# A change to a kernel

A Trainium2 kernel in raw Bass. Each change is traced through the code before it is run; then its result is given, and at the end why.

## The inputs

From the reference program:

~~~python
kernel_name = 'mk_decoder_preln_d1_seqx_r8_3be545'
~~~

The reference program's inputs, by name, type and shape:

~~~text
x: float32 [4, 256, 256]
itok_BxS_13_99985: int32 [4, 256]
ctx_2048: float32 [4, 256, 256]
L0_attn_W_attn: float32 [256, 768]
L0_attn_W_proj: float32 [256, 256]
L0_attn_lambda_q1: float32 [256]
L0_attn_lambda_k1: float32 [256]
L0_attn_lambda_q2: float32 [256]
L0_attn_lambda_k2: float32 [256]
L0_ffn_router_w: float32 [256, 8]
L0_ffn_w1: float32 [8, 256, 1024]
L0_ffn_w2: float32 [8, 512, 256]
L0_ffn_w_gate: float32 [256, 1024]
L0_ffn_w_up: float32 [256, 1024]
L0_ffn_w_down: float32 [1024, 256]
~~~

## The kernel

This version passes the check below. Parts that the changes do not touch are left out, as marked.

~~~python
from contextlib import ExitStack
import numpy as np
import concourse.bass as bass
from concourse import mybir
F32 = mybir.dt.float32
BF16 = mybir.dt.bfloat16
I32 = mybir.dt.int32
U32 = mybir.dt.uint32
ALU = mybir.AluOpType
ACT = mybir.ActivationFunctionType
AXX = mybir.AxisListType.X
P = 128
B, S, D = 4, 256, 256
T = B * S
TT = T // P
TB = S // P
HALF = T // 2
TH = HALF // P
KD = D // P
H = 16
HD = D // H
HP = 32
Q4 = 4
NQ = H // Q4
LAMBDA_INIT = 0.2
SCALE = float(HD // 2) ** -0.5
EPS = 1e-5
Q_PARTS = (0, 0, 1, 0, 2, 1)
K_PARTS = (0, 1, 0, 2, 0, 1)
NT = len(Q_PARTS)
KS_ROWS = NT * HD
KA_ROWS = KS_ROWS + 3
XE = 4
VOCAB = 12500
PER_X = VOCAB // XE
E = 8
INTER = 512
SHARED = 1024
NM = (T * 2 + E * (P - 1)) // P
MAGIC = float(0x5F3759DF)
S_IN_SLOT = (3, 3, 3, 3, 3, 1, 0, 0)
def decoder_layer(nc, x, ids, ctxT, w_qk, w_v, w_proj, lam_vecs, router_w, w1, w2, w_gate, w_up, w_down,
                  ident_c, sel_c, coef_c, iota_c, before_c, tiles_c, out):
    with ExitStack() as ctx:
        def sb(name, shape, dt=F32):
            return ctx.enter_context(nc.sbuf_tensor(name, shape, dt))
        def sem(name):
            return ctx.enter_context(nc.semaphore(name))
# ... lines 49 to 54 left out
        pre = sb("pre", [P, 6144])
        wqk = pre[:, 0:1024].rearrange("p (k n) -> p k n", k=KD)
        wv = pre[:, 1024:1536].rearrange("p (k n) -> p k n", k=KD)
        wp = pre[:, 1536:2560].rearrange("p (q n) -> p q n", q=NQ)
        fq = pre[:, 2560:3584].rearrange("p (s t) -> p s t", s=2)
        tq = pre[:, 3584:4608].rearrange("p (s t) -> p s t", s=2)
        idf = pre[:, 4608:5632]
        wsg = pre[:, 0:4096].rearrange("p (o k f) -> p o k f", o=2, k=KD)
        wsd = pre[:, 4096:6144].rearrange("p (k n) -> p k n", k=SHARED // P)
        ident = sb("ident", [P, P])
        sel = sb("sel", [P, P])
        coefc = sb("coefc", [P, 2])
        lamv = sb("lamv", [P, 4, D])
        lam = sb("lam", [P, 8])
        coef = sb("coef", [P, 1])
        big = sb("big", [P, 24576])
        qst = big[:, 0:8192].bitcast(BF16).rearrange("p (h t) -> p h t", h=H)
        kst = big[:, 8192:16384].bitcast(BF16).rearrange("p (h t) -> p h t", h=H)
        vall = big[:, 16384:18432].rearrange("p (t h d) -> p t h d", t=TT, h=H)
        vaug = big[:, 18432:19456].rearrange("p (t h d) -> p t h d", t=TB, h=H)
        pt = big[:, 19456:21504].rearrange("p (s n) -> p s n", s=2)
        osb = big[:, 21504:22528].rearrange("p (q t) -> p q t", q=NQ)
        onm = big[:, 22528:23552].rearrange("p (q t) -> p q t", q=NQ)
        rcp = big[:, 23552:23808]
        mid = sb("mid", [P, 6144])
        parts = mid[:, :].bitcast(BF16).rearrange("p (w j b t) -> p w j b t", w=2, j=3, b=2)
        rmax = sb("rmax", [P, TB, H])
        nmf = sb("nmf", [2 * H, 2, P])
        nmp = sb("nmp", [2 * H, 3, P], BF16)
# ... lines 84 to 93 left out
        before = sb("before", [P, P])
        beforeb = sb("beforeb", [P, P], BF16)
        onesb = sb("onesb", [P, P], BF16)
        tiles = sb("tiles", [1, NM, E - 1])
# ... lines 98 to 112 left out
        iota = sb("iota", [P, E])
# ... lines 114 to 123 left out
        ps_s = [ctx.enter_context(nc.psum_tensor(f"ps_s{i}", [P, 512], F32)) for i in range(2)]
        ps_t = [ctx.enter_context(nc.psum_tensor(f"ps_t{i}", [P, 1024], F32)) for i in range(2)]
        ps_o = ctx.enter_context(nc.psum_tensor("ps_o", [P, 512], F32))
        ps_m = ctx.enter_context(nc.psum_tensor("ps_m", [P, 512], F32))
        qk_dram = nc.dram_tensor("qk_parts", (2, 3, KD, P, T), BF16, kind="Internal").ap()
        xp_dram = nc.dram_tensor("routed_rows", (NM * P, D), F32, kind="Internal").ap()
        yp_dram = nc.dram_tensor("routed_out", (NM * P, D), F32, kind="Internal").ap()
        mx_dram = nc.dram_tensor("mx_parts", (3, TB, H, P), BF16, kind="Internal").ap()
        ld_x = [sem(f"ld_x{i}") for i in range(2)]
        ld_c = sem("ld_c")
# ... lines 134 to 152 left out
        qk_m = sem("qk_m")
        qk_l = sem("qk_l")
# ... lines 155 to 157 left out
        v_sb = sem("v_sb")
        s_ready = sem("s_ready")
        s_used = sem("s_used")
        rm_T = sem("rm_T")
        nm_ready = sem("nm_ready")
        aug_out = sem("aug_out")
        aug_in = sem("aug_in")
        t_ready = sem("t_ready")
        p_ready = sem("p_ready")
        pv_done = sem("pv_done")
        o_evac = sem("o_evac")
        bc_ready = sem("bc_ready")
        m_used = sem("m_used")
        on_ready = sem("on_ready")
        pr_ready = sem("pr_ready")
        vaug_ok = sem("vaug_ok")
        x1_ok = sem("x1_ok")
# ... lines 175 to 219 left out
        FS, FB = SHARED // P, INTER // P
        block = ctx.enter_context(nc.Block())
        class Steps:
            def __init__(self, eng, s):
                self.eng, self.s, self.n, self.off = eng, s, 0, None
            def done(self, ins):
                self.n += 1
                ins.then_inc(self.s, 1)
            def wait(self):
                self.eng.wait_ge(self.s, self.n if self.off is None else self.off + self.n)
        @block.sync
        def _(sp):
            for hf in range(2):
                sp.dma_start(xs[:, hf * TH:(hf + 1) * TH, :], x_rows[:, hf * TH:(hf + 1) * TH, :]).then_inc(ld_x[hf], 16)
            sp.dma_start(lamv[:], lam_vecs.partition_broadcast(P)).then_inc(ld_c, 16)
            sp.dma_start(coefc[:], coef_c).then_inc(ld_c, 16)
            sp.dma_start(iota[:], iota_c).then_inc(ld_c, 16)
            sp.dma_start(before[:], before_c).then_inc(ld_lt, 16)
            sp.dma_start(tiles[:], tiles_c).then_inc(ld_lt, 16)
            sp.dma_start(sel[:], sel_c).then_inc(ld_c, 16)
            sp.dma_start(wp[:], w_proj).then_inc(ld_wp, 16)
            sp.dma_start(idb, ids.partition_broadcast(P)).then_inc(ld_ids, 16)
            sp.dma_start(rw[:], router_w.rearrange("(k p) e -> p k e", p=P)).then_inc(ld_rw, 16)
# ... lines 243 to 261 left out
            def aug(b):
                sp.wait_ge(nm_ready, b + 1)
                sp.dma_start(mx_dram.rearrange("j t h n -> (t h) j n"), nmp[:, :, :]).then_inc(aug_out, 16)
                sp.wait_ge(aug_out, 16 * b + 16)
                for tt in range(TB):
                    sp.dma_start(qst[KS_ROWS:KA_ROWS, :, bass.ds(b * S + tt * P, P)],
                                 mx_dram[:, tt, :, :]).then_inc(aug_in, 16)
            aug(0)
            with sp.Fori(1, B) as b:
                aug(b)
            sp.wait_ge(pr_ready, B + 1)
            sp.wait_ge(mask_ok, 1)
            for o, w in enumerate((w_gate, w_up)):
                sp.dma_start(wsg[:, o, :, :], w.rearrange("(k p) f -> p k f", p=P)).then_inc(ld_ws, 16)
# ... lines 276 to 279 left out
            def load_rows(i, par):
                sp.wait_ge(xT_ps, i + 1)
                sp.dma_start(xt[:, par, :], xp_dram[bass.ds(i * P, P), :]).then_inc(ld_xt[par], 16)
# ... lines 283 to 326 left out
            def vcopy(b, src):
                pool.wait_ge(pv_done, 8 * b + 2)
                pool.tensor_copy(vaug[:, :, :, 0:HD], src).then_inc(vaug_ok, 1)
# ... lines 330 to 348 left out
            def store_rows(i, par):
                pool.wait_ge(my_sb, i + 3)
                pool.dma_start(yp_dram[bass.ds(i * P, P), :], ysb[:, par, :]).then_inc(y_out[par], 16)
# ... lines 352 to 363 left out
        def _(act):
# ... lines 365 to 371 left out
            def evac_hT(stage, hf, banks):
                for k in range(KD):
                    n = 4 * stage + 2 * hf + k + 1
                    act.wait_ge(hT_ps, n)
                    act.activation(hT[:, k, hf * HALF:(hf + 1) * HALF], banks[k], ACT.Copy).then_inc(hT_sb, 1)
# ... lines 377 to 389 left out
            def batch(b):
                for i in range(8):
                    act.wait_ge(t_ready, 8 * b + i + 1)
                    act.wait_ge(pv_done, 8 * b + i + 1)
                    act.activation(pt[:, i % 2, :], ps_t[i % 2][:], ACT.Exp).then_inc(p_ready, 1)
                    if (i % 2 == 0 and i > 0) or i == 7:
                        q = i // 2 - 1 if i < 7 else NQ - 1
                        act.wait_ge(pv_done, 8 * b + 2 * q + 4)
                        act.wait_ge(on_ready, 4 * b + q + 1)
                        act.activation(osb[:, q, :], ps_o[:, 0:S], ACT.Copy).then_inc(o_evac, 1)
            with act.Fori(0, B) as b:
                batch(b)
            LB = (ps_o[:], ps_m[:])
            for hf in range(2):
# ... lines 404 to 414 left out
            def shared_act(hf):
                for f in range(FS):
                    m = FS * hf + f
                    act.wait_ge(gu_ps, m + 1)
                    if m >= 2:
                        act.wait_ge(ga_ok, m - 1)
                    act.activation(sg[:, m % 2, :], ps_t[m % 2][:, 0:512], ACT.Silu).then_inc(gu_sg, 1)
            def tile_in(i, par):
                act.wait_ge(xT_ps, i + 3)
                act.wait_ge(mu_ps, i + 1)
                act.activation(xtT[:, par, :], ps_o[:, 0:D], ACT.Copy).then_inc(xT_sb, 1)
            def tile_silu(i, par):
                act.wait_ge(mg_ps, i + 1)
                act.wait_ge(ma_ok, i + 1)
                act.activation(msg[:, par, :], ps_t[par][:, 0:INTER], ACT.Silu).then_inc(m_sg, 1)
            def tile_turn(i, par):
                act.wait_ge(at_ps, i + 3)
                act.wait_ge(my_ps, i + 1)
                act.activation(maT[:, par, :], ps_m[:], ACT.Copy).then_inc(at_sb, 1)
# ... lines 434 to 445 left out
        def _(dve):
            mine = Steps(dve, dve_step)
            dve.sem_inc(s_used, 2)
            dve.sem_inc(on_ready, NQ)
            def layernorm(stage, hf, arrived):
                t0 = hf * TH
                for t in range(t0, t0 + TH):
                    arrived(t)
                    mine.done(dve.bn_stats(st6[:, t, :], xs[:, t, :]))
                mine.wait()
                for t in range(t0, t0 + TH):
                    mine.done(dve.bn_aggr(mv[:, t, :], st6[:, t, :]))
                mine.wait()
                ts = slice(t0, t0 + TH)
                var, half, y, a, c = (nw[:, i, ts] for i in range(5))
                mine.done(dve.tensor_scalar(var, mv[:, ts, 1], EPS, None, ALU.add))
                mine.wait()
                mine.done(dve.tensor_scalar(half.bitcast(I32), var.bitcast(I32), 1, None, ALU.logical_shift_right))
                mine.wait()
                mine.done(dve.tensor_scalar(y.bitcast(I32), half.bitcast(I32), -1.0, MAGIC, ALU.mult, ALU.add))
                mine.wait()
                for _ in range(4):
                    mine.done(dve.tensor_tensor(a, y, y, ALU.mult))
                    mine.wait()
                    mine.done(dve.scalar_tensor_tensor(out=c, in0=a, scalar=-0.5, in1=var, op0=ALU.mult, op1=ALU.mult))
                    mine.wait()
                    mine.done(dve.scalar_tensor_tensor(out=y, in0=c, scalar=1.5, in1=y, op0=ALU.add, op1=ALU.mult))
                    mine.wait()
                for t in range(t0, t0 + TH):
                    dve.tensor_scalar(hn[:, t, :], xs[:, t, :], mv[:, t, 0:1], nw[:, 2, t:t + 1],
                                      ALU.subtract, ALU.mult).then_inc(h_ready, 1)
            layernorm(0, 0, lambda t: dve.wait_ge(ld_x[0], 16))
            dve.wait_ge(ld_c, 64)
            for i in range(2):
                dve.tensor_tensor_reduce(lamv[:, 2 * i, :], lamv[:, 2 * i, :], lamv[:, 2 * i + 1, :], 1.0, 0.0,
                                         ALU.mult, ALU.add, lam[:, i:i + 1]).then_inc(lam_dot, 1)
            dve.wait_ge(lam_exp, 1)
            mine.done(dve.tensor_tensor(lam[:, 4:5], lam[:, 2:3], lam[:, 3:4], ALU.subtract))
            mine.wait()
            mine.done(dve.tensor_scalar(lam[:, 5:6], lam[:, 4:5], LAMBDA_INIT, None, ALU.add))
            mine.wait()
            dve.tensor_scalar(coef[:], coefc[:, 1:2], lam[:, 5:6], coefc[:, 0:1], ALU.mult, ALU.add).then_inc(coef_ok, 1)
            layernorm(0, 1, lambda t: dve.wait_ge(ld_x[1], 16))
            for hf in range(2):
                for n in range(4 * hf, 4 * hf + 4):
                    w, blk = (n % 4) // 2, n % 2
                    dve.wait_ge(qk_f, n + 1)
                    dve.wait_ge(qk_h, n + 1)
                    if n >= 2:
                        dve.wait_ge(qk_l, n - 1)
                        dve.wait_ge(qk_m, n - 1)
                    dve.tensor_tensor(tq[:, n % 2, :], fq[:, n % 2, :], parts[:, w, 0, blk, hf * HALF:(hf + 1) * HALF],
                                      ALU.subtract).then_inc(qk_t, 1)
                    dve.wait_ge(qk_m, n + 1)
                    dve.tensor_tensor(parts[:, w, 2, blk, hf * HALF:(hf + 1) * HALF], tq[:, n % 2, :], parts[:, w, 1, blk, hf * HALF:(hf + 1) * HALF],
                                      ALU.subtract).then_inc(qk_l, 1)
                for i, bank in enumerate((ps_o, ps_m)):
                    t = hf * TH + 2 * i
                    dve.wait_ge(v_ps, 2 * hf + i + 1)
                    dve.tensor_copy(vall[:, t:t + 2, :, :],
                                    bank[:].rearrange("p (t h d) -> p t h d", t=2, h=H)).then_inc(v_sb, 1)
            def score_max(n, h):
                dve.wait_ge(s_ready, n + 1)
                dve.tensor_reduce(rmax[:, :, h:h + 1], ps_s[h % 2][:].rearrange("p (t s) -> p t s", t=TB),
                                  AXX, ALU.max).then_inc(s_used, 1)
            def minus_max(b):
                dve.wait_ge(rm_T, b + 1)
                if not isinstance(b, int) or b > 0:
                    dve.wait_ge(aug_in, 32 * b)
                dve.tensor_scalar(nmf[:, 0, :], ps_m[0:2 * H, 0:P], -1.0, None, ALU.mult).then_inc(m_used, 1)
                dve.wait_ge(m_used, M_BEFORE(b, 3) + 1)
                mine.done(dve.tensor_copy(nmp[:, 0, :], nmf[:, 0, :]))
                mine.wait()
                mine.done(dve.tensor_tensor(nmf[:, 1, :], nmf[:, 0, :], nmp[:, 0, :], ALU.subtract))
                mine.wait()
                mine.done(dve.tensor_copy(nmp[:, 1, :], nmf[:, 1, :]))
                mine.wait()
                dve.tensor_tensor(nmp[:, 2, :], nmf[:, 1, :], nmp[:, 1, :], ALU.subtract).then_inc(nm_ready, 1)
            def normalise(b, q):
                dve.wait_ge(bc_ready, 4 * b + q + 1)
                mine.done(dve.reciprocal(rcp, ps_m[:, 0:S]))
                mine.wait()
                if q == 0:
                    dve.wait_ge(pr_ready, b + 1)
                dve.tensor_tensor(onm[:, q, :], osb[:, q, :], rcp, ALU.mult).then_inc(on_ready, 1)
            def M_BEFORE(b, k):
                return 0
            dve.sem_inc(pr_ready, 1)
            for h in range(H):
                score_max(h, h)
            dve.wait_ge(rm_T, 1)
            def minus_max_all(b, base):
                dve.wait_ge(rm_T, b + 1)
                if not (isinstance(b, int) and b == 0):
                    dve.wait_ge(aug_in, 32 * b)
                mine.done(dve.tensor_scalar(nmf[:, 0, :], ps_m[0:2 * H, 0:P], -1.0, None, ALU.mult))
                mine.wait()
                mine.done(dve.tensor_copy(nmp[:, 0, :], nmf[:, 0, :]))
                mine.wait()
                mine.done(dve.tensor_tensor(nmf[:, 1, :], nmf[:, 0, :], nmp[:, 0, :], ALU.subtract))
                mine.wait()
                mine.done(dve.tensor_copy(nmp[:, 1, :], nmf[:, 1, :]))
                mine.wait()
                dve.tensor_tensor(nmp[:, 2, :], nmf[:, 1, :], nmp[:, 1, :], ALU.subtract).then_inc(nm_ready, 1)
            minus_max_all(0, 0)
            def batch(b, more, tok):
                h = 0
                for i in range(8):
                    if more:
                        for _ in range(S_IN_SLOT[i]):
                            score_max(16 * b + 16 + h, h)
                            h += 1
                    if i in (3, 5, 7):
                        normalise(b, (i - 3) // 2)
                    if i == 6 and more:
                        minus_max_all(b + 1, None)
                normalise(b, NQ - 1)
                dve.wait_ge(pr_ready, b + 2)
                dve.scalar_tensor_tensor(out=tok, in0=ps_m[:], scalar=1.0 - LAMBDA_INIT, in1=tok,
                                         op0=ALU.mult, op1=ALU.add).then_inc(x1_ok, 1)
            PER = NQ + 4
            n0 = mine.n
            xflat = xs[:, :, :].rearrange("p t d -> p (t d)")
            with dve.Fori(0, B - 1) as b:
                mine.off = b * PER
                batch(b, True, xflat[:, bass.ds(b * (TB * D), TB * D)])
            assert mine.n == n0 + PER
            mine.off, mine.n = None, n0 + (B - 1) * PER
            batch(B - 1, False, xflat[:, (B - 1) * TB * D:B * TB * D])
            for hf in range(2):
                layernorm(1, hf, lambda t: dve.wait_ge(x1_ok, B))
            for hf in range(2):
                for n in range(8 * hf, 8 * hf + 8):
                    dve.wait_ge(xp_sg, n + 1)
# ... lines 580 to 611 left out
            def shared_mult(hf, fs):
                for f in fs:
                    m = FS * hf + f
                    dve.wait_ge(gu_sg, m + 1)
                    if hf == 1:
                        dve.wait_ge(gy_ps, TH)
                    dve.tensor_tensor(aT[:, f, :], ps_t[m % 2][:, 512:1024], sg[:, m % 2, :], ALU.mult).then_inc(ga_ok, 1)
            def shared_add(hf):
                for t in range(hf * TH, hf * TH + TH):
                    dve.wait_ge(gy_ps, t + 1)
                    dve.tensor_tensor(xs[:, t, :], ps_s[t % 2][:, 0:D], xs[:, t, :], ALU.add).then_inc(gy_ok, 1)
# ... lines 623 to 654 left out
            def tile_mult(i, par):
                dve.wait_ge(m_sg, i + 1)
                dve.wait_ge(mu_ps, i + 3)
                dve.wait_ge(at_ps, i + 1)
                dve.tensor_tensor(ma[:, par, :], ps_t[par][:, 512:1024], msg[:, par, :], ALU.mult).then_inc(ma_ok, 1)
            def tile_out(i, par, stored):
                dve.wait_ge(my_ps, i + 3)
                if stored is not None:
                    dve.wait_ge(y_out[par], stored)
                dve.tensor_copy(ysb[:, par, :], ps_s[par][:, 0:D]).then_inc(my_sb, 1)
# ... lines 665 to 695 left out
        def _(pe):
            def transposes(stage, hf, banks):
                for k in range(KD):
                    pe.wait_ge(h_ready, 8 * stage + TH * (hf + 1))
                    n = 4 * stage + 2 * hf + k
                    if n >= 2:
                        pe.wait_ge(hT_sb, n - 1)
                    for t in range(TH):
                        last = pe.transpose(banks[k][:, t * P:(t + 1) * P], hn[:, hf * TH + t, k * P:(k + 1) * P], ident[:])
                    last.then_inc(hT_ps, 1)
# ... lines 706 to 734 left out
            def scores(n, h, rows, keys):
                pe.wait_ge(s_used, n + 1)
                for tt in range(TB):
                    last = pe.matmul(ps_s[h % 2][:, tt * S:(tt + 1) * S], rows(h, tt), keys(h), start=True, stop=True)
                last.then_inc(s_ready, 1)
            def rows_of(b):
                return (lambda h, tt: qst[0:KS_ROWS, h, bass.ds(b * S + tt * P, P)],
                        lambda h: kst[0:KS_ROWS, h, bass.ds(b * S, S)])
            def max_rows(b):
                pe.wait_ge(s_used, 16 * b + 18)
                pe.transpose(ps_m[0:2 * H, 0:P], rmax[:, :, :].rearrange("p t h -> p (t h)"), ident[:]).then_inc(rm_T, 1)
            def batch(b, more):
                def exps_in(i):
                    q, st = i // 2, i % 2
                    pe.wait_ge(p_ready, 8 * b + i + 1)
                    for j in range(Q4):
                        h = Q4 * q + j
                        last = pe.matmul(ps_t[i % 2][:, j * S:(j + 1) * S], kst[0:KA_ROWS, h, bass.ds(b * S + st * P, P)],
                                         qst[0:KA_ROWS, h, bass.ds(b * S, S)], start=True, stop=True)
                    last.then_inc(t_ready, 1)
                def values(i):
                    q, st = i // 2, i % 2
                    pe.wait_ge(p_ready, 8 * b + i + 3)
                    if st == 0:
                        pe.wait_ge(o_evac, 4 * b + q + 1)
                    for j in range(Q4):
                        h = Q4 * q + j
                        last = pe.matmul(ps_o[HP * j:HP * (j + 1), 0:S], vaug[:, st, h, :], pt[:, i % 2, j * S:(j + 1) * S],
                                         start=(st == 0), stop=(st == TB - 1))
                    last.then_inc(pv_done, 1)
                def sums(q):
                    pe.wait_ge(o_evac, 4 * b + q + 2)
                    if q > 0:
                        pe.wait_ge(on_ready, 4 * b + q + 4)
                    if q == 2 and more:
                        pe.wait_ge(nm_ready, b + 2)
                    pe.matmul(ps_m[:, 0:S], sel[:], osb[:, q, :], start=True, stop=True).then_inc(bc_ready, 1)
                pe.wait_ge(aug_in, 32 * b + 32)
                pe.wait_ge(vaug_ok, b + 1)
                exps_in(0)
                h = 0
                for i in range(8):
                    if i < 7:
                        exps_in(i + 1)
                    if more:
                        rows, keys = rows_of(b + 1)
                        for _ in range(S_IN_SLOT[i]):
                            scores(16 * b + 16 + h, h, rows, keys)
                            h += 1
                    values(i)
                    if i in (3, 5, 7):
                        sums((i - 3) // 2)
                    if i == 6 and more:
                        pe.wait_ge(on_ready, 4 * b + 6)
                        max_rows(b + 1)
                sums(NQ - 1)
                pe.wait_ge(on_ready, 4 * b + 8)
                for tt in range(TB):
                    for q in range(NQ):
                        last = pe.matmul(ps_m[:, tt * D:(tt + 1) * D], onm[:, q, tt * P:(tt + 1) * P], wp[:, q, :],
                                         start=(q == 0), stop=(q == NQ - 1))
                last.then_inc(pr_ready, 1)
                pe.wait_ge(x1_ok, b + 1)
            pe.wait_ge(qk_in[0], 192)
            rows, keys = rows_of(0)
            for h in range(H):
                scores(h, h, lambda h, tt: qst[0:KS_ROWS, h, tt * P:(tt + 1) * P], lambda h: kst[0:KS_ROWS, h, 0:S])
            pe.wait_ge(v_sb, 4)
            max_rows(0)
            pe.wait_ge(qk_in[1], 192)
            pe.wait_ge(qk_h, 8)
            pe.wait_ge(s_const, 2)
            pe.wait_ge(ld_wp, 16)
            pe.wait_ge(ld_c, 64)
            pe.wait_ge(nm_ready, 1)
            with pe.Fori(0, B - 1) as b:
                batch(b, True)
            batch(B - 1, False)
            for hf in range(2):
                transposes(1, hf, (ps_o, ps_m))
            pe.wait_ge(ld_ct, 16)
# ... lines 816 to 846 left out
            def shared_up(hf, fs):
                tok = slice(hf * HALF, (hf + 1) * HALF)
                for f in fs:
                    m = FS * hf + f
                    if m >= 2:
                        pe.wait_ge(ga_ok, m - 1)
                    for o in range(2):
                        for k in range(KD):
                            last = pe.matmul(ps_t[m % 2][:, o * 512:(o + 1) * 512], wsg[:, o, k, f * P:(f + 1) * P],
                                             hT[:, k, tok], start=(k == 0), stop=(k == KD - 1))
                    last.then_inc(gu_ps, 1)
            def shared_down(hf):
                pe.wait_ge(ga_ok, FS * (hf + 1))
                for t in range(TH):
                    tt = hf * TH + t
                    if t >= 2:
                        pe.wait_ge((gy_ok, fin_ok)[hf], tt - 1)
                    for f in range(FS):
                        last = pe.matmul(ps_s[tt % 2][:, 0:D], aT[:, f, t * P:(t + 1) * P], wsd[:, f, :],
                                         start=(f == 0), stop=(f == FS - 1))
                    last.then_inc(gy_ps, 1)
# ... lines 868 to 885 left out
            def expert_of(i):
                return pe.value_load(eid[0:1, bass.ds(i, 1)], min_val=0, max_val=E - 1)
            def turn_rows(i, par, loads):
                pe.wait_ge(ld_xt[par], loads)
                pe.wait_ge(xT_sb, i) if not isinstance(i, int) or i > 0 else None
                for k in range(KD):
                    last = pe.transpose(ps_o[:, k * P:(k + 1) * P], xt[:, par, k * P:(k + 1) * P], ident[:])
                last.then_inc(xT_ps, 1)
            def up(i, par):
                e = expert_of(i)
                pe.wait_ge(xT_sb, i + 1)
                pe.wait_ge(ma_ok, i + 1)
                for o, done in ((0, mg_ps), (1, mu_ps)):
                    for k in range(KD):
                        last = pe.matmul(ps_t[par][:, o * 512:(o + 1) * 512], xtT[:, par, k * P:(k + 1) * P],
                                         big[:, bass.ds(e * W1S + (2 * k + o) * INTER, INTER)],
                                         start=(k == 0), stop=(k == KD - 1))
                    last.then_inc(done, 1)
            def turn_hidden(i, par):
                pe.wait_ge(ma_ok, i + 3)
                pe.wait_ge(at_sb, i) if not isinstance(i, int) or i > 0 else None
                for f in range(FB):
                    last = pe.transpose(ps_m[:, f * P:(f + 1) * P], ma[:, par, f * P:(f + 1) * P], ident[:])
                last.then_inc(at_ps, 1)
            def down(i, par):
                e = expert_of(i)
                pe.wait_ge(at_sb, i + 1)
                pe.wait_ge(my_sb, i + 1)
                for f in range(FB):
                    last = pe.matmul(ps_s[par][:, 0:D], maT[:, par, f * P:(f + 1) * P],
                                     big[:, bass.ds(e * W2S + W2O + f * D, D)], start=(f == 0), stop=(f == FB - 1))
                last.then_inc(my_ps, 1)
# ... lines 918 to 935 left out
def _consts():
    p = np.arange(P)
    ident = np.eye(P, dtype=np.float32)
    sel = (p[:, None] == (p[None, :] // HP) * HP + HD).astype(np.float32)
    first = (p % HD) < HD // 2
    coef = np.stack([np.where(first, SCALE, 0.0), np.where(first, 0.0, -SCALE)], axis=1).astype(np.float32)
    iota = np.tile(np.arange(E, dtype=np.float32), (P, 1))
    before = (p[:, None] < p[None, :]).astype(np.float32)
    tiles = np.repeat(np.arange(NM, dtype=np.float32)[:, None], E - 1, axis=1)[None]
    return {"ident": ident, "sel": sel, "coef": coef, "iota": iota, "before": before, "tiles": tiles}
def kernel(x, itok_BxS_13_99985, ctx_2048, L0_attn_W_attn, L0_attn_W_proj, L0_attn_lambda_q1, L0_attn_lambda_k1,
           L0_attn_lambda_q2, L0_attn_lambda_k2, L0_ffn_router_w, L0_ffn_w1, L0_ffn_w2, L0_ffn_w_gate, L0_ffn_w_up,
           L0_ffn_w_down):
    import concourse.bacc as _bacc
    from concourse.bass_utils import run_bass_kernel_spmd as _run
    C = D // 2
    w = np.asarray(L0_attn_W_attn)
    q1, k1, q2, k2 = (w[:, i * C:(i + 1) * C].reshape(D, H, HD // 2) for i in range(4))
    wq = np.concatenate([q1, q2], axis=2).reshape(D, D)
    wk = np.concatenate([k1, k2], axis=2).reshape(D, D)
    wqk = np.concatenate([wq, wk], axis=1).reshape(KD, P, 2 * D).transpose(1, 0, 2)
    wv = w[:, 4 * C:].reshape(KD, P, D).transpose(1, 0, 2)
    wp = np.zeros((NQ, Q4, HP, D), np.float32)
    wp[:, :, :HD, :] = np.asarray(L0_attn_W_proj).reshape(NQ, Q4, HD, D)
    wp = wp.reshape(NQ, P, D).transpose(1, 0, 2)
    ctxT = np.asarray(ctx_2048).transpose(2, 0, 1).reshape(KD, P, XE, D).transpose(1, 2, 0, 3)
    lam_vecs = np.stack([np.asarray(L0_attn_lambda_q1), np.asarray(L0_attn_lambda_k1),
                         np.asarray(L0_attn_lambda_q2), np.asarray(L0_attn_lambda_k2)])
    c = _consts()
    arrays = {
        "x": x, "ids": np.asarray(itok_BxS_13_99985).reshape(T), "ctxT": ctxT, "w_qk": wqk, "w_v": wv, "w_proj": wp,
        "lam_vecs": lam_vecs, "router_w": L0_ffn_router_w, "w1": L0_ffn_w1, "w2": L0_ffn_w2,
        "w_gate": L0_ffn_w_gate, "w_up": L0_ffn_w_up, "w_down": L0_ffn_w_down,
        "ident_c": c["ident"], "sel_c": c["sel"], "coef_c": c["coef"], "iota_c": c["iota"],
        "before_c": c["before"], "tiles_c": c["tiles"],
    }
    nc = _bacc.Bacc("TRN2", target_bir_lowering=False, num_devices=1)
    feeds, args = {}, []
    for name, a in arrays.items():
        a = np.ascontiguousarray(a)
        feeds[f"in_{name}"] = a
        args.append(nc.dram_tensor(f"in_{name}", a.shape, mybir.dt.from_np(a.dtype), kind="ExternalInput").ap())
    args.append(nc.dram_tensor("out_0", (B, S, D), F32, kind="ExternalOutput").ap())
    decoder_layer(nc, *args)
    r = _run(nc, [feeds], core_ids=[0])
    return r.results[0]["out_0"]
~~~

## The check

Each version is built for the chip and then run in the instruction-level simulator with its race detector on. The run must end, and the outputs must be finite and agree with the reference within bounds. A version can fail by a data race, a semaphore race, a deadlock, NaN or inf, wrong values, a read of memory that it has not written, or a refusal by the build. The simulator fills memory that was never written with NaN and refuses most reads of bytes that still belong to an earlier tile.

## Change 1, to the kernel above

~~~diff
--- before.py
+++ after.py
@@ -38,9 +38,10 @@
 SHARED = 1024
 NM = (T * 2 + E * (P - 1)) // P
 MAGIC = float(0x5F3759DF)
-S_IN_SLOT = (3, 3, 3, 3, 3, 1, 0, 0)
+HEADS_IN_SLOT = (2, 2, 1, 1, 2, 1, 1, 1)
+HEADS_AT_END = (3, 2)
 def decoder_layer(nc, x, ids, ctxT, w_qk, w_v, w_proj, lam_vecs, router_w, w1, w2, w_gate, w_up, w_down,
-                  ident_c, sel_c, coef_c, iota_c, before_c, tiles_c, out):
+                  ident_c, coef_c, iota_c, before_c, tiles_c, out):
     with ExitStack() as ctx:
         def sb(name, shape, dt=F32):
             return ctx.enter_context(nc.sbuf_tensor(name, shape, dt))
@@ -55,14 +56,13 @@
         pre = sb("pre", [P, 6144])
         wqk = pre[:, 0:1024].rearrange("p (k n) -> p k n", k=KD)
         wv = pre[:, 1024:1536].rearrange("p (k n) -> p k n", k=KD)
-        wp = pre[:, 1536:2560].rearrange("p (q n) -> p q n", q=NQ)
+        wp = pre[:, 1536:2048].rearrange("p (k n) -> p k n", k=KD)
         fq = pre[:, 2560:3584].rearrange("p (s t) -> p s t", s=2)
         tq = pre[:, 3584:4608].rearrange("p (s t) -> p s t", s=2)
         idf = pre[:, 4608:5632]
         wsg = pre[:, 0:4096].rearrange("p (o k f) -> p o k f", o=2, k=KD)
         wsd = pre[:, 4096:6144].rearrange("p (k n) -> p k n", k=SHARED // P)
         ident = sb("ident", [P, P])
-        sel = sb("sel", [P, P])
         coefc = sb("coefc", [P, 2])
         lamv = sb("lamv", [P, 4, D])
         lam = sb("lam", [P, 8])
@@ -74,8 +74,9 @@
         vaug = big[:, 18432:19456].rearrange("p (t h d) -> p t h d", t=TB, h=H)
         pt = big[:, 19456:21504].rearrange("p (s n) -> p s n", s=2)
         osb = big[:, 21504:22528].rearrange("p (q t) -> p q t", q=NQ)
-        onm = big[:, 22528:23552].rearrange("p (q t) -> p q t", q=NQ)
-        rcp = big[:, 23552:23808]
+        onn = big[:, 22528:23040].rearrange("p (t h d) -> p t h d", t=TB, h=H)
+        onT = big[:, 23040:23552].rearrange("p (t k n) -> p t k n", t=TB, k=KD)
+        rcp = sb("rcp", [P, TB, Q4])
         mid = sb("mid", [P, 6144])
         parts = mid[:, :].bitcast(BF16).rearrange("p (w j b t) -> p w j b t", w=2, j=3, b=2)
         rmax = sb("rmax", [P, TB, H])
@@ -166,8 +167,10 @@
         p_ready = sem("p_ready")
         pv_done = sem("pv_done")
         o_evac = sem("o_evac")
-        bc_ready = sem("bc_ready")
-        m_used = sem("m_used")
+        ot_ready = sem("ot_ready")
+        bt_ready = sem("bt_ready")
+        onT_ok = sem("onT_ok")
+        nm_read = sem("nm_read")
         on_ready = sem("on_ready")
         pr_ready = sem("pr_ready")
         vaug_ok = sem("vaug_ok")
@@ -236,7 +239,6 @@
             sp.dma_start(iota[:], iota_c).then_inc(ld_c, 16)
             sp.dma_start(before[:], before_c).then_inc(ld_lt, 16)
             sp.dma_start(tiles[:], tiles_c).then_inc(ld_lt, 16)
-            sp.dma_start(sel[:], sel_c).then_inc(ld_c, 16)
             sp.dma_start(wp[:], w_proj).then_inc(ld_wp, 16)
             sp.dma_start(idb, ids.partition_broadcast(P)).then_inc(ld_ids, 16)
             sp.dma_start(rw[:], router_w.rearrange("(k p) e -> p k e", p=P)).then_inc(ld_rw, 16)
@@ -266,10 +268,11 @@
                 for tt in range(TB):
                     sp.dma_start(qst[KS_ROWS:KA_ROWS, :, bass.ds(b * S + tt * P, P)],
                                  mx_dram[:, tt, :, :]).then_inc(aug_in, 16)
-            aug(0)
-            with sp.Fori(1, B) as b:
+            for b in range(B):
+                if b > 0:
+                    sp.wait_ge(aug_in, 32 * b)
                 aug(b)
-            sp.wait_ge(pr_ready, B + 1)
+            sp.wait_ge(x1_ok, B + 1)
             sp.wait_ge(mask_ok, 1)
             for o, w in enumerate((w_gate, w_up)):
                 sp.dma_start(wsg[:, o, :, :], w.rearrange("(k p) f -> p k f", p=P)).then_inc(ld_ws, 16)
@@ -395,8 +398,10 @@
                     if (i % 2 == 0 and i > 0) or i == 7:
                         q = i // 2 - 1 if i < 7 else NQ - 1
                         act.wait_ge(pv_done, 8 * b + 2 * q + 4)
-                        act.wait_ge(on_ready, 4 * b + q + 1)
+                        act.wait_ge(ot_ready, 4 * b + q + 1)
                         act.activation(osb[:, q, :], ps_o[:, 0:S], ACT.Copy).then_inc(o_evac, 1)
+                act.wait_ge(bt_ready, b + 2)
+                act.activation(onT.rearrange("p t k n -> p (t k n)"), ps_m[:], ACT.Copy).then_inc(onT_ok, 1)
             with act.Fori(0, B) as b:
                 batch(b)
             LB = (ps_o[:], ps_m[:])
@@ -446,7 +451,6 @@
         def _(dve):
             mine = Steps(dve, dve_step)
             dve.sem_inc(s_used, 2)
-            dve.sem_inc(on_ready, NQ)
             def layernorm(stage, hf, arrived):
                 t0 = hf * TH
                 for t in range(t0, t0 + TH):
@@ -464,7 +468,7 @@
                 mine.wait()
                 mine.done(dve.tensor_scalar(y.bitcast(I32), half.bitcast(I32), -1.0, MAGIC, ALU.mult, ALU.add))
                 mine.wait()
-                for _ in range(4):
+                for _ in range(3):
                     mine.done(dve.tensor_tensor(a, y, y, ALU.mult))
                     mine.wait()
                     mine.done(dve.scalar_tensor_tensor(out=c, in0=a, scalar=-0.5, in1=var, op0=ALU.mult, op1=ALU.mult))
@@ -475,7 +479,7 @@
                     dve.tensor_scalar(hn[:, t, :], xs[:, t, :], mv[:, t, 0:1], nw[:, 2, t:t + 1],
                                       ALU.subtract, ALU.mult).then_inc(h_ready, 1)
             layernorm(0, 0, lambda t: dve.wait_ge(ld_x[0], 16))
-            dve.wait_ge(ld_c, 64)
+            dve.wait_ge(ld_c, 48)
             for i in range(2):
                 dve.tensor_tensor_reduce(lamv[:, 2 * i, :], lamv[:, 2 * i, :], lamv[:, 2 * i + 1, :], 1.0, 0.0,
                                          ALU.mult, ALU.add, lam[:, i:i + 1]).then_inc(lam_dot, 1)
@@ -486,6 +490,12 @@
             mine.wait()
             dve.tensor_scalar(coef[:], coefc[:, 1:2], lam[:, 5:6], coefc[:, 0:1], ALU.mult, ALU.add).then_inc(coef_ok, 1)
             layernorm(0, 1, lambda t: dve.wait_ge(ld_x[1], 16))
+            def third_part(n):
+                hf, w, blk = n // 4, (n % 4) // 2, n % 2
+                tok = slice(hf * HALF, (hf + 1) * HALF)
+                dve.wait_ge(qk_m, n + 1)
+                dve.tensor_tensor(parts[:, w, 2, blk, tok], tq[:, n % 2, :], parts[:, w, 1, blk, tok],
+                                  ALU.subtract).then_inc(qk_l, 1)
             for hf in range(2):
                 for n in range(4 * hf, 4 * hf + 4):
                     w, blk = (n % 4) // 2, n % 2
@@ -496,9 +506,9 @@
                         dve.wait_ge(qk_m, n - 1)
                     dve.tensor_tensor(tq[:, n % 2, :], fq[:, n % 2, :], parts[:, w, 0, blk, hf * HALF:(hf + 1) * HALF],
                                       ALU.subtract).then_inc(qk_t, 1)
-                    dve.wait_ge(qk_m, n + 1)
-                    dve.tensor_tensor(parts[:, w, 2, blk, hf * HALF:(hf + 1) * HALF], tq[:, n % 2, :], parts[:, w, 1, blk, hf * HALF:(hf + 1) * HALF],
-                                      ALU.subtract).then_inc(qk_l, 1)
+                    if n % 4:
+                        third_part(n - 1)
+                third_part(4 * hf + 3)
                 for i, bank in enumerate((ps_o, ps_m)):
                     t = hf * TH + 2 * i
                     dve.wait_ge(v_ps, 2 * hf + i + 1)
@@ -510,10 +520,10 @@
                                   AXX, ALU.max).then_inc(s_used, 1)
             def minus_max(b):
                 dve.wait_ge(rm_T, b + 1)
-                if not isinstance(b, int) or b > 0:
-                    dve.wait_ge(aug_in, 32 * b)
-                dve.tensor_scalar(nmf[:, 0, :], ps_m[0:2 * H, 0:P], -1.0, None, ALU.mult).then_inc(m_used, 1)
-                dve.wait_ge(m_used, M_BEFORE(b, 3) + 1)
+                if not (isinstance(b, int) and b == 0):
+                    dve.wait_ge(aug_out, 16 * b)
+                dve.tensor_scalar(nmf[:, 0, :], ps_m[0:2 * H, 0:P], -1.0, None, ALU.mult).then_inc(nm_read, 1)
+                dve.wait_ge(nm_read, b + 1)
                 mine.done(dve.tensor_copy(nmp[:, 0, :], nmf[:, 0, :]))
                 mine.wait()
                 mine.done(dve.tensor_tensor(nmf[:, 1, :], nmf[:, 0, :], nmp[:, 0, :], ALU.subtract))
@@ -522,58 +532,50 @@
                 mine.wait()
                 dve.tensor_tensor(nmp[:, 2, :], nmf[:, 1, :], nmp[:, 1, :], ALU.subtract).then_inc(nm_ready, 1)
             def normalise(b, q):
-                dve.wait_ge(bc_ready, 4 * b + q + 1)
-                mine.done(dve.reciprocal(rcp, ps_m[:, 0:S]))
+                dve.wait_ge(ot_ready, 4 * b + q + 5)
+                quad = ps_m[:, 0:TB * P].rearrange("p (t j c) -> p t j c", t=TB, j=Q4)
+                mine.done(dve.reciprocal(rcp[:], quad[:, :, :, HD]))
                 mine.wait()
                 if q == 0:
-                    dve.wait_ge(pr_ready, b + 1)
-                dve.tensor_tensor(onm[:, q, :], osb[:, q, :], rcp, ALU.mult).then_inc(on_ready, 1)
-            def M_BEFORE(b, k):
-                return 0
-            dve.sem_inc(pr_ready, 1)
-            for h in range(H):
-                score_max(h, h)
-            dve.wait_ge(rm_T, 1)
-            def minus_max_all(b, base):
-                dve.wait_ge(rm_T, b + 1)
-                if not (isinstance(b, int) and b == 0):
-                    dve.wait_ge(aug_in, 32 * b)
-                mine.done(dve.tensor_scalar(nmf[:, 0, :], ps_m[0:2 * H, 0:P], -1.0, None, ALU.mult))
-                mine.wait()
-                mine.done(dve.tensor_copy(nmp[:, 0, :], nmf[:, 0, :]))
-                mine.wait()
-                mine.done(dve.tensor_tensor(nmf[:, 1, :], nmf[:, 0, :], nmp[:, 0, :], ALU.subtract))
-                mine.wait()
-                mine.done(dve.tensor_copy(nmp[:, 1, :], nmf[:, 1, :]))
-                mine.wait()
-                dve.tensor_tensor(nmp[:, 2, :], nmf[:, 1, :], nmp[:, 1, :], ALU.subtract).then_inc(nm_ready, 1)
-            minus_max_all(0, 0)
+                    dve.wait_ge(bt_ready, b + 1)
+                dve.tensor_tensor(onn[:, :, Q4 * q:Q4 * (q + 1), :], quad[:, :, :, 0:HD],
+                                  rcp[:].unsqueeze(3).broadcast_to([P, TB, Q4, HD]), ALU.mult).then_inc(on_ready, 1)
+            dve.sem_inc(x1_ok, 1)
+            for b in range(2):
+                for h in range(H):
+                    score_max(H * b + h, h)
+                minus_max(b)
             def batch(b, more, tok):
-                h = 0
+                heads = iter(range(H))
+                def maxima(n):
+                    if more:
+                        for _ in range(n):
+                            h = next(heads)
+                            score_max(H * b + 2 * H + h, h)
                 for i in range(8):
-                    if more:
-                        for _ in range(S_IN_SLOT[i]):
-                            score_max(16 * b + 16 + h, h)
-                            h += 1
+                    maxima(HEADS_IN_SLOT[i])
                     if i in (3, 5, 7):
                         normalise(b, (i - 3) // 2)
-                    if i == 6 and more:
-                        minus_max_all(b + 1, None)
+                maxima(0)
                 normalise(b, NQ - 1)
-                dve.wait_ge(pr_ready, b + 2)
+                for n in HEADS_AT_END:
+                    maxima(n)
+                dve.wait_ge(pr_ready, b + 1)
                 dve.scalar_tensor_tensor(out=tok, in0=ps_m[:], scalar=1.0 - LAMBDA_INIT, in1=tok,
                                          op0=ALU.mult, op1=ALU.add).then_inc(x1_ok, 1)
-            PER = NQ + 4
-            n0 = mine.n
+                if more:
+                    minus_max(b + 2)
             xflat = xs[:, :, :].rearrange("p t d -> p (t d)")
-            with dve.Fori(0, B - 1) as b:
-                mine.off = b * PER
-                batch(b, True, xflat[:, bass.ds(b * (TB * D), TB * D)])
-            assert mine.n == n0 + PER
-            mine.off, mine.n = None, n0 + (B - 1) * PER
-            batch(B - 1, False, xflat[:, (B - 1) * TB * D:B * TB * D])
-            for hf in range(2):
-                layernorm(1, hf, lambda t: dve.wait_ge(x1_ok, B))
+            for first, more in ((0, True), (2, False)):
+                per = NQ + (3 if more else 0)
+                n0 = mine.n
+                with dve.Fori(first, first + 2) as b:
+                    mine.off = (b - first) * per
+                    batch(b, more, xflat[:, bass.ds(b * (TB * D), TB * D)])
+                assert mine.n == n0 + per
+                mine.off, mine.n = None, n0 + 2 * per
+            for hf in range(2):
+                layernorm(1, hf, lambda t: dve.wait_ge(x1_ok, B + 1))
             for hf in range(2):
                 for n in range(8 * hf, 8 * hf + 8):
                     dve.wait_ge(xp_sg, n + 1)
@@ -741,9 +743,17 @@
                 return (lambda h, tt: qst[0:KS_ROWS, h, bass.ds(b * S + tt * P, P)],
                         lambda h: kst[0:KS_ROWS, h, bass.ds(b * S, S)])
             def max_rows(b):
-                pe.wait_ge(s_used, 16 * b + 18)
+                pe.wait_ge(s_used, H * b + H + 2)
                 pe.transpose(ps_m[0:2 * H, 0:P], rmax[:, :, :].rearrange("p t h -> p (t h)"), ident[:]).then_inc(rm_T, 1)
             def batch(b, more):
+                heads = iter(range(H))
+                if more:
+                    rows, keys = rows_of(b + 2)
+                def maxima(n):
+                    if more:
+                        for _ in range(n):
+                            h = next(heads)
+                            scores(H * b + 2 * H + h, h, rows, keys)
                 def exps_in(i):
                     q, st = i // 2, i % 2
                     pe.wait_ge(p_ready, 8 * b + i + 1)
@@ -762,54 +772,64 @@
                         last = pe.matmul(ps_o[HP * j:HP * (j + 1), 0:S], vaug[:, st, h, :], pt[:, i % 2, j * S:(j + 1) * S],
                                          start=(st == 0), stop=(st == TB - 1))
                     last.then_inc(pv_done, 1)
-                def sums(q):
+                def turn_quad(q):
                     pe.wait_ge(o_evac, 4 * b + q + 2)
-                    if q > 0:
-                        pe.wait_ge(on_ready, 4 * b + q + 4)
-                    if q == 2 and more:
-                        pe.wait_ge(nm_ready, b + 2)
-                    pe.matmul(ps_m[:, 0:S], sel[:], osb[:, q, :], start=True, stop=True).then_inc(bc_ready, 1)
+                    if q == 0:
+                        pe.wait_ge(x1_ok, b + 1)
+                        pe.wait_ge(nm_read, b + 2 if more else B)
+                    else:
+                        pe.wait_ge(on_ready, 4 * b + q)
+                    for tt in range(TB):
+                        last = pe.transpose(ps_m[:, tt * P:(tt + 1) * P], osb[:, q, tt * P:(tt + 1) * P], ident[:])
+                    last.then_inc(ot_ready, 1)
                 pe.wait_ge(aug_in, 32 * b + 32)
                 pe.wait_ge(vaug_ok, b + 1)
                 exps_in(0)
-                h = 0
                 for i in range(8):
                     if i < 7:
                         exps_in(i + 1)
-                    if more:
-                        rows, keys = rows_of(b + 1)
-                        for _ in range(S_IN_SLOT[i]):
-                            scores(16 * b + 16 + h, h, rows, keys)
-                            h += 1
+                    maxima(HEADS_IN_SLOT[i])
                     values(i)
                     if i in (3, 5, 7):
-                        sums((i - 3) // 2)
-                    if i == 6 and more:
-                        pe.wait_ge(on_ready, 4 * b + 6)
-                        max_rows(b + 1)
-                sums(NQ - 1)
-                pe.wait_ge(on_ready, 4 * b + 8)
+                        turn_quad((i - 3) // 2)
+                turn_quad(NQ - 1)
+                maxima(HEADS_AT_END[0])
+                pe.wait_ge(on_ready, 4 * b + 4)
                 for tt in range(TB):
-                    for q in range(NQ):
-                        last = pe.matmul(ps_m[:, tt * D:(tt + 1) * D], onm[:, q, tt * P:(tt + 1) * P], wp[:, q, :],
-                                         start=(q == 0), stop=(q == NQ - 1))
+                    rows_n = onn[:, tt, :, :].rearrange("p h d -> p (h d)")
+                    for k in range(KD):
+                        last = pe.transpose(ps_m[:, (KD * tt + k) * P:(KD * tt + k + 1) * P], rows_n[:, k * P:(k + 1) * P],
+                                            ident[:])
+                last.then_inc(bt_ready, 1)
+                maxima(HEADS_AT_END[1])
+                pe.wait_ge(onT_ok, b + 1)
+                for tt in range(TB):
+                    for k in range(KD):
+                        last = pe.matmul(ps_m[:, tt * D:(tt + 1) * D], onT[:, tt, k, :], wp[:, k, :],
+                                         start=(k == 0), stop=(k == KD - 1))
                 last.then_inc(pr_ready, 1)
-                pe.wait_ge(x1_ok, b + 1)
+                if more:
+                    pe.wait_ge(x1_ok, b + 2)
+                    max_rows(b + 2)
+            pe.sem_inc(ot_ready, NQ)
+            pe.sem_inc(bt_ready, 1)
             pe.wait_ge(qk_in[0], 192)
-            rows, keys = rows_of(0)
-            for h in range(H):
-                scores(h, h, lambda h, tt: qst[0:KS_ROWS, h, tt * P:(tt + 1) * P], lambda h: kst[0:KS_ROWS, h, 0:S])
-            pe.wait_ge(v_sb, 4)
-            max_rows(0)
+            for b in range(2):
+                for h in range(H):
+                    scores(H * b + h, h, lambda h, tt: qst[0:KS_ROWS, h, b * S + tt * P:b * S + (tt + 1) * P],
+                           lambda h: kst[0:KS_ROWS, h, b * S:(b + 1) * S])
+                if b == 0:
+                    pe.wait_ge(v_sb, 4)
+                else:
+                    pe.wait_ge(nm_read, 1)
+                max_rows(b)
             pe.wait_ge(qk_in[1], 192)
             pe.wait_ge(qk_h, 8)
             pe.wait_ge(s_const, 2)
             pe.wait_ge(ld_wp, 16)
-            pe.wait_ge(ld_c, 64)
-            pe.wait_ge(nm_ready, 1)
-            with pe.Fori(0, B - 1) as b:
-                batch(b, True)
-            batch(B - 1, False)
+            for first, more in ((0, True), (2, False)):
+                with pe.Fori(first, first + 2) as b:
+                    batch(b, more)
             for hf in range(2):
                 transposes(1, hf, (ps_o, ps_m))
             pe.wait_ge(ld_ct, 16)
@@ -936,13 +956,12 @@
 def _consts():
     p = np.arange(P)
     ident = np.eye(P, dtype=np.float32)
-    sel = (p[:, None] == (p[None, :] // HP) * HP + HD).astype(np.float32)
     first = (p % HD) < HD // 2
     coef = np.stack([np.where(first, SCALE, 0.0), np.where(first, 0.0, -SCALE)], axis=1).astype(np.float32)
     iota = np.tile(np.arange(E, dtype=np.float32), (P, 1))
     before = (p[:, None] < p[None, :]).astype(np.float32)
     tiles = np.repeat(np.arange(NM, dtype=np.float32)[:, None], E - 1, axis=1)[None]
-    return {"ident": ident, "sel": sel, "coef": coef, "iota": iota, "before": before, "tiles": tiles}
+    return {"ident": ident, "coef": coef, "iota": iota, "before": before, "tiles": tiles}
 def kernel(x, itok_BxS_13_99985, ctx_2048, L0_attn_W_attn, L0_attn_W_proj, L0_attn_lambda_q1, L0_attn_lambda_k1,
            L0_attn_lambda_q2, L0_attn_lambda_k2, L0_ffn_router_w, L0_ffn_w1, L0_ffn_w2, L0_ffn_w_gate, L0_ffn_w_up,
            L0_ffn_w_down):
@@ -955,9 +974,7 @@
     wk = np.concatenate([k1, k2], axis=2).reshape(D, D)
     wqk = np.concatenate([wq, wk], axis=1).reshape(KD, P, 2 * D).transpose(1, 0, 2)
     wv = w[:, 4 * C:].reshape(KD, P, D).transpose(1, 0, 2)
-    wp = np.zeros((NQ, Q4, HP, D), np.float32)
-    wp[:, :, :HD, :] = np.asarray(L0_attn_W_proj).reshape(NQ, Q4, HD, D)
-    wp = wp.reshape(NQ, P, D).transpose(1, 0, 2)
+    wp = np.asarray(L0_attn_W_proj).reshape(KD, P, D).transpose(1, 0, 2)
     ctxT = np.asarray(ctx_2048).transpose(2, 0, 1).reshape(KD, P, XE, D).transpose(1, 2, 0, 3)
     lam_vecs = np.stack([np.asarray(L0_attn_lambda_q1), np.asarray(L0_attn_lambda_k1),
                          np.asarray(L0_attn_lambda_q2), np.asarray(L0_attn_lambda_k2)])
@@ -966,7 +983,7 @@
         "x": x, "ids": np.asarray(itok_BxS_13_99985).reshape(T), "ctxT": ctxT, "w_qk": wqk, "w_v": wv, "w_proj": wp,
         "lam_vecs": lam_vecs, "router_w": L0_ffn_router_w, "w1": L0_ffn_w1, "w2": L0_ffn_w2,
         "w_gate": L0_ffn_w_gate, "w_up": L0_ffn_w_up, "w_down": L0_ffn_w_down,
-        "ident_c": c["ident"], "sel_c": c["sel"], "coef_c": c["coef"], "iota_c": c["iota"],
+        "ident_c": c["ident"], "coef_c": c["coef"], "iota_c": c["iota"],
         "before_c": c["before"], "tiles_c": c["tiles"],
     }
     nc = _bacc.Bacc("TRN2", target_bir_lowering=False, num_devices=1)
~~~

### Trace

1. Hunks in order.
- Constants: `HEADS_IN_SLOT`, `HEADS_AT_END` replace `S_IN_SLOT`; `sel_c` leaves the signature.
- Buffers: `wp` becomes `pre[:, 1536:2048]`; `sel` goes; `onm` becomes `onn` (22528:23040) and `onT` (23040:23552); `rcp` becomes its own [P,2,4].
- Semaphores: `bc_ready`, `m_used` go; `ot_ready`, `bt_ready`, `onT_ok`, `nm_read` arrive.
- SP: the sel load goes; `aug` is unrolled with a wait on `aug_in`; the weight load waits on `x1_ok`.
- ACT: evacuation waits on `ot_ready`; a new copy goes from `ps_m` to `onT`.
- DVE: the `on_ready` seed goes; three Newton steps; `ld_c` 48; `third_part` is delayed by one; new `minus_max`, `normalise`, batch loop and counts.
- PE: `maxima` runs two batches ahead; `turn_quad`, the `onn` transposes and a new projection appear; `ot_ready` and `bt_ready` are seeded.
- Host: `sel` goes and `wp` is packed without padding.

2. Head counts. `HEADS_IN_SLOT` sums to 2+2+1+1+2+1+1+1 = 11, and `HEADS_AT_END` adds 5, giving 16. PE and DVE use the same lists. Score index: `H * b + 2 * H + h`, so b=0 gives 32..47 and b=1 gives 48..63, after 0..31 in the prologue. `scores` waits `s_used >= n + 1`; with seed 2 that means maximum n-2 is done, so `ps_s[h % 2]` is free.

3. Is `rmax` overwritten before it is transposed? DVE runs 16 maxima, then `minus_max(b)` with `rm_T >= b + 1`, before any maximum of the next batch. In the loop `minus_max(b + 2)` ends the batch. `max_rows(b)` waits `s_used >= 16b + 18`, exactly 2 + 16(b+1). Closed both ways.

4. Are the q/k rows there for batch 1 in the prologue? `qk_in[0]` covers token half 0, 512 tokens, which is batches 0 and 1. Batches 2 and 3 are scored after `pe.wait_ge(qk_in[1], 192)`. Closed.

5. `nmp`, `mx_dram` and `qst`. `minus_max(b)` waits `aug_out >= 16b`, so the DMA reading `nmp` for b-1 has landed. SP waits `aug_in >= 32b` before the next write of `mx_dram`, so both reads have landed. The Trainium skill's DMA page warns that two DMAs in flight on one semaphore can fill each other's count. Here PE waits 32b+32, all that is issued by then, and SP issues no more until 32(b+1) is met. The `qst` columns differ per batch. Closed.

6. `ps_m`, owner by owner.
- `max_rows(0)` follows `v_sb >= 4`; `max_rows(1)` follows `nm_read >= 1`.
- Batch 0 `turn_quad(0)` waits `nm_read >= 2` and `x1_ok >= 1` (seed). Batch 1 waits 3 and 2. Batches 2 and 3 wait `nm_read >= 4`; `minus_max(0..3)` gives four in all.
- `turn_quad(q)` for q>0 waits `on_ready >= 4b + q`, with no seed now: the previous `normalise` has finished, its reciprocal included, since `mine.wait()` precedes the multiply.
- The `onn` transposes wait `on_ready >= 4b + 4`, the projection waits `onT_ok >= b + 1`, and the add waits `pr_ready >= b + 1`, whose seed was removed.
- `max_rows(b + 2)` waits `x1_ok >= b + 2`, which is seed 1 plus b+1 adds.
No two engines can be in the bank together, so no collision of the kind the Trainium skill's PSUM page describes.

7. `osb`. ACT writes quad q after `ot_ready >= 4b + q + 1`. With seed 4, b=0 passes at once; b=1, q=0 needs 5, the first real `turn_quad`. `normalise` waits `4b + q + 5`, the matching transpose: b=0, q=0 is 5; b=3, q=3 is 20 = 4+16. `osb` is no longer read by DVE, so releasing it at the transpose is enough.

8. `onn` and `onT`. `normalise(b, 0)` waits `bt_ready >= b + 1`: seed for b=0, the transposes of batch b-1 later. ACT waits `bt_ready >= b + 2`. Could ACT overwrite `onT` while the projection of b-1 reads it? That `bt_ready` comes from transposes issued after the projection on PE, and the Trainium skill's tensor page says MATMULs start and complete in program order. Closed.

9. Can the engines block each other? In slot 3 PE does its maxima, `values(3)`, `turn_quad(0)`, needing `o_evac` from ACT's i=2, whose exps were issued in slot 1. DVE does the slot's maxima, then `normalise(0)`. At the end PE runs: turn 3, 3 scores, onn transposes, 2 scores, projection. DVE runs: normalise 3, 3 maxima, 2 maxima, add. ACT's final wait on `bt_ready` needs nothing from the next batch. After the add, PE passes `x1_ok` and issues `max_rows`; DVE's `minus_max(b+2)` then runs and feeds `aug(b+2)`, needed two batches later. No cycle.

10. `third_part`. n=1: after its `tq[1]` write, part 0 runs with `qk_m >= 1`. n=2 waits `qk_l >= 1`, already given, before rewriting `tq[0]`. n=3 waits 2, given at n=2. Part 3 runs after the inner loop; n=4 waits 3, and 4 are given. A two-slot `fq` producer needs at most n-1 parts, which holds. That producer is left out. Its own waits are unseen; the printed order supplies every two-slot requirement.

11. DVE step counts. `normalise` gives 1 per quad, `minus_max` gives 3: 4+3 = 7 with `more`, 4 without, equal to `per`. `mine.off = (b - first) * per` and the reset `n0 + 2 * per` agree.

12. Operand legality. `quad` is [P,2,4,32] over `ps_m[:, 0:256]`; column 16 is the sum, because `values` puts head j at partitions 32j. The reciprocal is [P,2,4] on both sides. The multiply has one PSUM input, one SBUF input broadcast along HD, and output [P,2,4,16], three free dimensions. GpSimd touches no PSUM here. The unprinted columns 17..31 of `vaug` must be finite already, since the old `sel` matmul multiplied them by zero.

13. Values. `onn` row order is h*16+d; transpose k takes columns 128k.., so `onT[:, tt, k, :]` matches `wp` row k*128+p, packed by `reshape(KD, P, D)`. `wp` is [P,2,256] = 512 columns. Three Newton steps from about 3.4% error go through 2e-3 and 5e-6 to fp32 rounding. No loss that a bound would notice.

14. `ld_c` now receives lamv, coefc, iota: 48, and the DVE wait is 48; PE's wait went with `sel`. The argument lists agree. SP's weight load over `pre` waits `x1_ok >= 5`, after the last add and so after the last read of `wp`. `layernorm(1)` also waits 5. Hidden waits on `x1_ok`, `pr_ready` or `ld_c` cannot be judged.

15. Weighing. No fault was found. The riskiest new access is the shared use of `ps_m` by PE, ACT and DVE; it is closed by the waits of step 6, among them `pe.wait_ge(nm_read, b + 2 if more else B)`, `pe.wait_ge(on_ready, 4 * b + q)` and `pe.wait_ge(onT_ok, b + 1)`. The residual risk lies in unprinted waits. The forecast is a pass.

Verdict before the run: it passes the check (chance of passing: 85 in 100).

### Result

The version passed the check.

## Why change 1 passed

A near version failed with a data race:

~~~text
RaceCondition: Single-core race (core 0)
WRITE(mx_parts) without proper synchronization with prior op READ(mx_parts) that updates aug_in to 16, but this WRITE only waited on aug_in >= 0. Both are SDMA packets (numbered per (queue, engine) ring, over the whole run, in the order their producers registered them): prior is packets on HWDGE queue of SP (qSPDynamicHW) engines 0,1,2 (#49 on engine 0); current is packets on HWDGE queue of SP (qSPDynamicHW) engines 0,1,2,3,4,5,6,7,8,9,10,11,12,13,14,15 (#51 on engine 0): the two DMAs spray these bytes over their engines differently (or the simulator does not know which engine moves which byte [cut]
[cut]
~~~

From that version to this one:

~~~diff
--- before.py
+++ after.py
@@ -269,6 +269,7 @@
                     sp.dma_start(qst[KS_ROWS:KA_ROWS, :, bass.ds(b * S + tt * P, P)],
                                  mx_dram[:, tt, :, :]).then_inc(aug_in, 16)
-            aug(0)
-            with sp.Fori(1, B) as b:
+            for b in range(B):
+                if b > 0:
+                    sp.wait_ge(aug_in, 32 * b)
                 aug(b)
             sp.wait_ge(x1_ok, B + 1)
~~~

The place most easily broken is `mx_dram`, one DRAM buffer reused by every batch: `aug(b)` writes it from `nmp` and two DMAs read it into `qst`.

In the kernel before the change, `minus_max_all` waited `aug_in >= 32 * b` before it raised `nm_ready`, so SP's `nm_ready` wait also ordered the earlier reads. The change weakens that DVE wait to `aug_out >= 16 * b`, which only frees `nmp`. The protection now comes from SP's own `sp.wait_ge(aug_in, 32 * b)`: two reads of 16 per batch must be complete before the next write.

The near version had `aug(0)` and the `Fori` loop without that wait. Its message shows a write of `mx_parts` that "only waited on aug_in >= 0" after a read that updates `aug_in` to 16. The read sits on engines 0,1,2, fitting its leading dimension of 3; the write sits on 16. The message names the buffer but no batch; `aug(1)` against a read of `aug(0)` is likely.

The rule comes from the skill's DMA page and the message: one queue does not order two DMAs that spray the shared bytes over their engines differently; the full completion count does. In the printed code, `ps_m` is handed on by `nm_read`, `on_ready`, `onT_ok`, `pr_ready` and `x1_ok`, among others.

On a chip. No chip run of this version is shown, and a pass in the simulator leaves that open.

The trace in hindsight. The forecast was right. Step 5 decided it: it quotes `aug_in >= 32b` before the next write of `mx_dram` and concludes that both reads have landed, which is exactly what the near version lacked. Step 15 ranks `ps_m` as the riskiest access; the near run shows that `mx_dram` was the place that broke. Step 10 (the `fq` producer), step 12 (`vaug` columns 17 to 31) and step 14 (hidden waits) rested on left-out lines; the pass settles those doubts for the simulator only.

To carry over. When a change weakens a wait on one engine, check which other engine relied on it through a later semaphore: a DRAM scratch buffer rewritten by a DMA that sprays its bytes over the engines differently from its earlier reads needs a wait that covers those reads, since sharing a queue does not order them.
